# Expert feed-forward phase: packed expert codes in the page rows, one register load per group, and a deeper page pipeline with a third hidden buffer

A Trainium2 kernel in raw Bass, reviewed for correctness before it was run.

## The reference

~~~python
import numpy as np
import jax
import jax.numpy as jnp
def _softmax(x, axis=-1):
    return jax.nn.softmax(x, axis=axis)
def _gelu(x):
    return jax.nn.gelu(x, approximate=True)
def _silu(x):
    return jax.nn.silu(x)
def _sigmoid(x):
    return jax.nn.sigmoid(x)
def _layernorm(x, axis=-1, eps=1e-05):
    m = jnp.mean(x, axis=axis, keepdims=True)
    v = jnp.var(x, axis=axis, keepdims=True)
    return (x - m) / jnp.sqrt(v + eps)
def _scatter_add(tgt, idx, src, axis=0):
    return tgt.at[idx].add(src)
def _segment_sum(src, seg, n):
    return jax.ops.segment_sum(src, seg, n)
kernel_name = 'mk_metaformer_d1_conv_nchw256_r4_e692e5'
def setup_inputs(seed: int=0):
    np.random.seed(seed)
    _w = jnp.asarray
    def _rec_inputs():
        import jax
        import jax.numpy as jnp
        _gk = jax.random.key(seed)
        x = -0.0003929 + 0.9999 * jax.random.normal(jax.random.fold_in(_gk, 1), (16, 64, 32, 32), jnp.float32)
        return x
    x = _rec_inputs()
    def _L0_conv_setup():
        import jax, jax.numpy as jnp
        import numpy as np
        @jax.custom_vjp
        def bsign(x):
            return jnp.sign(x)
        def _bsign_fwd(x):
            return (jnp.sign(x), x)
        def _bsign_bwd(x, g):
            return (g * (jnp.abs(x) <= 1.0).astype(g.dtype),)
        bsign.defvjp(_bsign_fwd, _bsign_bwd)
        def _conv(x, w):
            return jax.lax.conv_general_dilated(x, w, window_strides=(1, 1), padding='VALID', dimension_numbers=('NCHW', 'OIHW', 'NCHW'))
        def _bn(x, gamma, beta, mean, var, eps=1e-05):
            inv = gamma * jax.lax.rsqrt(var + eps)
            return x * inv[None, :, None, None] + (beta - mean * inv)[None, :, None, None]
        def _pad(x):
            return jnp.pad(x, ((0, 0), (0, 0), (0, 1), (1, 1)))
        key = jax.random.key(seed)
        k0, k1, k2 = jax.random.split(key, 3)
        B, C, H, W = (16, 64, 32, 32)
        x = jax.random.normal(k0, (B, C, H, W), jnp.float32)
        w1 = jax.random.normal(k1, (C, C, 2, 3), jnp.float32) * 0.05
        w2 = jax.random.normal(k2, (C, C, 2, 3), jnp.float32) * 0.05
        ones = jnp.ones((C,), jnp.float32)
        zeros = jnp.zeros((C,), jnp.float32)
        return dict(x=x, w1=w1, gamma1=ones, beta1=zeros, mean1=zeros, var1=ones, w2=w2, gamma2=ones, beta2=zeros, mean2=zeros, var2=ones)
    _L0_conv_all = _L0_conv_setup()
    _L0_conv_in = {k: v for k, v in _L0_conv_all.items() if k in ('w1', 'gamma1', 'beta1', 'mean1', 'var1', 'w2', 'gamma2', 'beta2', 'mean2', 'var2')}
    del _L0_conv_all
    def _L0_ffn_setup():
        import jax, jax.numpy as jnp
        import numpy as np
        D_MODEL = 64
        N_EXPERTS = 16
        HIDDEN = 128
        SCALE = 0.02
        key = jax.random.key(seed)
        ks = jax.random.split(key, 5)
        x = jax.random.normal(ks[0], (4, 2048, D_MODEL), dtype=jnp.float32)
        gate_w = jax.random.normal(ks[1], (D_MODEL, N_EXPERTS), dtype=jnp.float32) * SCALE
        gate_b = jnp.zeros((N_EXPERTS,), dtype=jnp.float32)
        w1 = jax.random.normal(ks[2], (N_EXPERTS, D_MODEL, HIDDEN), dtype=jnp.float32) * SCALE
        w2 = jax.random.normal(ks[3], (N_EXPERTS, D_MODEL, HIDDEN), dtype=jnp.float32) * SCALE
        w3 = jax.random.normal(ks[4], (N_EXPERTS, HIDDEN, D_MODEL), dtype=jnp.float32) * SCALE
        return {'x': x, 'gate_w': gate_w, 'gate_b': gate_b, 'w1': w1, 'w2': w2, 'w3': w3}
    _L0_ffn_all = _L0_ffn_setup()
    _L0_ffn_in = {k: v for k, v in _L0_ffn_all.items() if k in ('gate_w', 'gate_b', 'w1', 'w2', 'w3')}
    del _L0_ffn_all
    return {'x': x, 'L0_conv_w1': _L0_conv_in['w1'], 'L0_conv_gamma1': _L0_conv_in['gamma1'], 'L0_conv_beta1': _L0_conv_in['beta1'], 'L0_conv_mean1': _L0_conv_in['mean1'], 'L0_conv_var1': _L0_conv_in['var1'], 'L0_conv_w2': _L0_conv_in['w2'], 'L0_conv_gamma2': _L0_conv_in['gamma2'], 'L0_conv_beta2': _L0_conv_in['beta2'], 'L0_conv_mean2': _L0_conv_in['mean2'], 'L0_conv_var2': _L0_conv_in['var2'], 'L0_ffn_gate_w': _L0_ffn_in['gate_w'], 'L0_ffn_gate_b': _L0_ffn_in['gate_b'], 'L0_ffn_w1': _L0_ffn_in['w1'], 'L0_ffn_w2': _L0_ffn_in['w2'], 'L0_ffn_w3': _L0_ffn_in['w3']}
def reference(x, L0_conv_w1, L0_conv_gamma1, L0_conv_beta1, L0_conv_mean1, L0_conv_var1, L0_conv_w2, L0_conv_gamma2, L0_conv_beta2, L0_conv_mean2, L0_conv_var2, L0_ffn_gate_w, L0_ffn_gate_b, L0_ffn_w1, L0_ffn_w2, L0_ffn_w3):
    import jax
    import jax.numpy as jnp
    def _L0_conv_ref(x, w1, gamma1, beta1, mean1, var1, w2, gamma2, beta2, mean2, var2):
        import jax, jax.numpy as jnp
        import numpy as np
        @jax.custom_vjp
        def bsign(x):
            return jnp.sign(x)
        def _bsign_fwd(x):
            return (jnp.sign(x), x)
        def _bsign_bwd(x, g):
            return (g * (jnp.abs(x) <= 1.0).astype(g.dtype),)
        bsign.defvjp(_bsign_fwd, _bsign_bwd)
        def _conv(x, w):
            return jax.lax.conv_general_dilated(x, w, window_strides=(1, 1), padding='VALID', dimension_numbers=('NCHW', 'OIHW', 'NCHW'))
        def _bn(x, gamma, beta, mean, var, eps=1e-05):
            inv = gamma * jax.lax.rsqrt(var + eps)
            return x * inv[None, :, None, None] + (beta - mean * inv)[None, :, None, None]
        def _pad(x):
            return jnp.pad(x, ((0, 0), (0, 0), (0, 1), (1, 1)))
        out = _pad(x)
        out = _conv(bsign(out), bsign(w1))
        out = jax.nn.relu(_bn(out, gamma1, beta1, mean1, var1))
        out = _pad(out)
        out = _conv(bsign(out), bsign(w2))
        out = _bn(out, gamma2, beta2, mean2, var2) + x
        return jax.nn.relu(out)
    def _L0_ffn_ref(x, gate_w, gate_b, w1, w2, w3):
        import jax, jax.numpy as jnp
        import numpy as np
        D_MODEL = 64
        N_EXPERTS = 16
        HIDDEN = 128
        SCALE = 0.02
        n_experts = w1.shape[0]
        logits = jnp.einsum('bsd,de->bse', x, gate_w) + gate_b
        probs = jax.nn.softmax(logits, axis=-1)
        top_probs, top_idx = jax.lax.top_k(probs, 2)
        top_probs = top_probs / jnp.sum(top_probs, axis=-1, keepdims=True)
        dispatch = jnp.sum(jax.nn.one_hot(top_idx, n_experts, dtype=x.dtype) * top_probs[..., None], axis=-2)
        h1 = jnp.einsum('bsd,edh->bseh', x, w1)
        h2 = jnp.einsum('bsd,edh->bseh', x, w2)
        hidden = jax.nn.silu(h1) * h2
        expert_out = jnp.einsum('bseh,eho->bseo', hidden, w3)
        return jnp.einsum('bseo,bse->bso', expert_out, dispatch)
    def _gn(v, G=32, eps=1e-05):
        B_, C_, H_, W_ = v.shape
        g = v.reshape(B_, G, C_ // G, H_, W_)
        m = jnp.mean(g, axis=(2, 3, 4), keepdims=True)
        s = jnp.var(g, axis=(2, 3, 4), keepdims=True)
        return ((g - m) / jnp.sqrt(s + eps)).reshape(v.shape)
    def _ln_c(v, eps=1e-06):
        m = jnp.mean(v, axis=1, keepdims=True)
        s = jnp.var(v, axis=1, keepdims=True)
        return (v - m) / jnp.sqrt(s + eps)
    def _ln_t(v, eps=1e-05):
        m = jnp.mean(v, axis=-1, keepdims=True)
        s = jnp.var(v, axis=-1, keepdims=True)
        return (v - m) / jnp.sqrt(s + eps)
    def _to_tokens(v):
        B_, C_, H_, W_ = v.shape
        return v.reshape(B_, C_, H_ * W_).transpose(0, 2, 1)
    def _from_tokens(t, like):
        B_, C_, H_, W_ = like.shape
        return t.transpose(0, 2, 1).reshape(B_, C_, H_, W_)
    x = x + _L0_conv_ref(_ln_c(x), L0_conv_w1, L0_conv_gamma1, L0_conv_beta1, L0_conv_mean1, L0_conv_var1, L0_conv_w2, L0_conv_gamma2, L0_conv_beta2, L0_conv_mean2, L0_conv_var2)
    t = _to_tokens(x)
    t = t + _L0_ffn_ref(_ln_t(t), L0_ffn_gate_w, L0_ffn_gate_b, L0_ffn_w1, L0_ffn_w2, L0_ffn_w3)
    x = _from_tokens(t, x)
    return x
_drawn_inputs = setup_inputs
def setup_inputs(seed=0):
    import zlib
    import numpy as np
    out = dict(_drawn_inputs(seed))
    spreads = {'L0_conv_gamma1': (1.0, 0.2),
     'L0_conv_beta1': (0.0, 0.1),
     'L0_conv_mean1': (0.0, 0.1),
     'L0_conv_var1': (1.0, 0.2),
     'L0_conv_gamma2': (1.0, 0.2),
     'L0_conv_beta2': (0.0, 0.8),
     'L0_conv_mean2': (0.0, 0.8),
     'L0_conv_var2': (1.0, 0.2),
     'L0_ffn_gate_b': (0.0, 0.8)}
    factors = {'L0_ffn_gate_w': 8.0, 'L0_ffn_w1': 8.0, 'L0_ffn_w2': 8.0, 'L0_ffn_w3': 8.0}
    for name, (base, spread) in spreads.items():
        noise = np.random.default_rng([zlib.crc32(name.encode()), seed]).standard_normal(out[name].shape)
        drawn = base * np.exp(spread * noise) if base else spread * noise
        out[name] = jnp.asarray(drawn.astype(out[name].dtype))
    for name, factor in factors.items():
        out[name] = (out[name] * factor).astype(out[name].dtype)
    return out
~~~

## The kernel before

This version passed the check below.

Parts that the change does not touch are left out, as marked.

~~~python
from contextlib import ExitStack
import concourse.bass as bass
from concourse import mybir
ALU = mybir.AluOpType
ACT = mybir.ActivationFunctionType
AX = mybir.AxisListType
F32 = mybir.dt.float32
F32R = mybir.dt.float32r
BF16 = mybir.dt.bfloat16
F16 = mybir.dt.float16
U32 = mybir.dt.uint32
I32 = mybir.dt.int32
P = 128
EPS_CONV_LN = 1e-6
EPS_TOKEN_LN = 1e-5
EPS_BN = 1e-5
MASKED = -3.0e38
LEAST_WEIGHT = 2.0 ** -30
EXPONENT_BITS = 0x7F800000
LINES = 20
PER_LINE = 4
def times(a, b):
    if a == 0 or b == 0:
        return 0
    return (0, 1, 2, 3)[1 + (a - 1 + b - 1) % 3]
def expert_on(line, place):
    if line >= 16:
        return 4 * (line - 16) + place
    return 4 * place + (times(line // 4, place) ^ (line % 4))
AT_OFFSET, AT_WEIGHT, AT_TOKEN, ROW = 64, 68, 72, 76
NOWHERE = 1 << 20
def metaformer_kernel(nc, x, w1, gamma1, beta1, mean1, var1, w2, gamma2, beta2, mean2, var2,
                      gate_w, gate_b, ffn_w1, ffn_w2, ffn_w3, out):
    B, C, H, W = x.shape
    E, D, HID = ffn_w1.shape
    _, _, KH, KW = w1.shape
    HW = H * W
    PAIRS = B // 2
    CW = 512
    CH = HW // CW
    ROWS = CW // W
    TPC = CW // P
    TILES = 2 * CH * TPC
    TOKENS = B * HW
    PAGES = TOKENS // P + LINES - 1
    BY = 4
    GROUPS = -(-PAGES // BY)
    STRIDE = 2 * D
    PAYLOADS = 3
    LOADS = 8
    OUTS = 4
    TAPS = [(i, j) for i in range(KH) for j in range(KW)]
    assert C == D == 64 and 2 * C == P and HID == P and CH == 2 and E == 16 and TILES == 16
    x_pairs = x.rearrange("(q two) c h w -> q (two c) (h w)", two=2)
    out_pairs = out.rearrange("(q two) c h w -> q (two c) (h w)", two=2)
    pages = nc.dram_tensor("pages", [GROUPS * BY * P, ROW], F32, kind="Internal").ap()
    results = nc.dram_tensor("results", [TOKENS, D], F32, kind="Internal").ap()
    with ExitStack() as ctx:
        def sb(name, shape, dt):
            return ctx.enter_context(nc.sbuf_tensor(name, shape, dt))
        def bank(name, cols=CW):
            return ctx.enter_context(nc.psum_tensor(name, [P, cols], F32))
        def sem(name):
            return ctx.enter_context(nc.semaphore(name))
# ... lines 65 to 83 left out
        first_rank = sb("first_rank", [P, E], F32)
        rank_int = sb("rank_int", [P, E], I32)
        place_int = sb("place_int", [P, 1], I32)
        place_bits = sb("place_bits", [P, 8], I32)
        place = sb("place", [P, 8], F32)
        counted = sb("counted", [P, 8], I32)
        counted_f = sb("counted_f", [P, 8], F32)
        on_line = sb("on_line", [P, LINES], F32)
        on_tile = sb("on_tile", [P, 8], F32)
        incident = sb("incident", [P, 8, LINES], BF16)
        codes = sb("codes", [P, LINES], F32)
        token_int = sb("token_int", [P, TILES], I32)
        both_eps = sb("both_eps", [P, 2], F32)
        up_raw = sb("up_raw", [P, 2, E, HID], F32)
        up_w = sb("up_w", [P, E, 2, 2, HID], F32R)
        down_raw = sb("down_raw", [P, E, D], F32)
        down_w = sb("down_w", [P, E, STRIDE], F16)
        blank = up_w[:, :, :, :, :].rearrange("p e a m h -> p (e a m h)").bitcast(F32)[:, 0:37 * ROW]
        blank = blank.rearrange("p (r w) -> p r w", w=ROW)
        largest = sb("largest", [P, 3], F32)
        largest_all = sb("largest_all", [P, 3], F32)
# ... lines 105 to 108 left out
        xc = sb("xc", [P, HW], F32)
        sq = sb("sq", [P, HW], F32)
        sq2 = sb("sq2", [P, HW], F32)
        var_eps = sb("var_eps", [P, 2, TILES], F32)
# ... lines 113 to 125 left out
        pick2 = sb("pick2", [P, TILES, E], F32)
        best = sb("best", [P, 4, TILES], F32)
        gap = sb("gap", [P, TILES], F32)
        gap_tanh = sb("gap_tanh", [P, TILES], F32)
        share = sb("share", [P, 2, TILES], F32)
        chosen = sb("chosen", [P, TILES, E], BF16)
        chosen_t = sb("chosen_t", [P, 2, P], BF16)
        by_y = sb("by_y", [P, TILES, PER_LINE], F32)
        line_hot = sb("line_hot", [P, TILES + 1, LINES], BF16)
        upright = sb("upright", [P, TILES], F32)
        coded = sb("coded", [P, TILES, LINES], F32)
        code = sb("code", [P, TILES], F32)
        code_int = sb("code_int", [P, TILES], I32)
        rank_old = sb("rank_old", [P, TILES, LINES], F32)
        slot = sb("slot", [P, TILES], F32)
        slot_int = [sb(f"slot_int{i}", [P, TILES], U32) for i in range(PAYLOADS)]
        payload = [sb(f"payload{i}", [P, TILES, ROW], F32) for i in range(PAYLOADS)]
        filled_int = sb("filled_int", [P, LINES], I32)
        left_int = sb("left_int", [P, LINES], I32)
        left_b = sb("left_b", [P, LINES], BF16)
        full = sb("full", [P, LINES], F32)
        begun = [sb(f"begun{i}", [P, LINES], F32) for i in range(2)]
        added = sb("added", [P, LINES], F32)
        summed = [sb(f"summed{i}", [P, 17 + LINES], F32) for i in range(2)]
        offset = sb("offset", [P, LINES], F32)
        base = sb("base", [P, LINES], F32)
        back = sb("back", [P, LINES], F32)
        base_old = sb("base_old", [P, LINES], F32)
        page_in = [sb(f"page_in{i}", [P, BY, ROW], F32) for i in range(LOADS)]
        xs = [sb(f"xs{i}", [P, CW], F32R) for i in range(2)]
        act_s = [sb(f"act_s{i}", [P, CW], F32) for i in range(2)]
        scaled = sb("scaled", [P, CW], F32)
        hidden = [sb(f"hidden{i}", [P, CW], F32) for i in range(2)]
        hidden_hi = [sb(f"hidden_hi{i}", [P, CW], F16) for i in range(2)]
        hidden_lo = [sb(f"hidden_lo{i}", [P, CW], F16) for i in range(2)]
        low_sum = [sb(f"low_sum{i}", [P, BY, D], F32) for i in range(2)]
        result = [sb(f"result{i}", [P, BY, D], F32) for i in range(LOADS)]
        result_in = [up_w[:, 2 * q:2 * q + 2, :, :, :].rearrange("p e a m h -> p (e a m h)").bitcast(F32)
                     .rearrange("p (t d) -> p t d", d=D) for q in range(PAIRS)]
        out_sb = [up_raw[:, i // 2, 8 * (i % 2):8 * (i % 2) + 8, :].rearrange("p e h -> p (e h)") for i in range(OUTS)]
        up = [bank(f"up{i}", 2 * CW) for i in range(2)]
        turn = [bank(f"turn{i}") for i in range(2)]
        small = bank("small")
        lines = bank("lines")
        cen = [up[0][:, c * CW:(c + 1) * CW] for c in range(CH)]
        cv = [up[1][:, c * CW:(c + 1) * CW] for c in range(CH)]
        var_ps = [small[:, n * TILES:(n + 1) * TILES] for n in range(2)]
        gate_ps = small[:, 32:32 + TILES * E]
# ... lines 174 to 196 left out
        scattered = [sem(f"scattered{i}") for i in range(PAYLOADS)]
        page_loaded = [sem(f"page_loaded{i}") for i in range(LOADS)]
        rows_turned, xs_hi_ready, xs_ready = sem("rows_turned"), sem("xs_hi_ready"), sem("xs_ready")
        up_ready, silu_done, hidden_done = sem("up_ready"), sem("silu_done"), sem("hidden_done")
        hidden_turned, hi_done, lo_done = sem("hidden_turned"), sem("hi_done"), sem("lo_done")
        down_done, low_read, result_ready = sem("down_done"), sem("low_read"), sem("result_ready")
        returned = [sem(f"returned{i}") for i in range(LOADS)]
        result_loaded = [sem(f"result_loaded{q}") for q in range(PAIRS)]
        back_ready, back_read = sem("back_ready"), sem("back_read")
        stored = [sem(f"stored{i}") for i in range(OUTS)]
        PM_IDENT, PM_MEAN, PM_GATE, PM_TABLES, PM_BN = 3, 8, 11, 36, 37
        DM_CENTER, DM_ZEROS, DM_TWICE, DM_EPS, DM_ALL = 5, 8, 10, 12, 15
        WM_LARGEST, WM_SCALED, WM_ALL = 4, 13, 14
        block = ctx.enter_context(nc.Block())
        def cols(c):
            return slice(c * CW, (c + 1) * CW)
        def pages_of(g):
            return min(BY, PAGES - BY * g)
        last_down = {BY * g + pages_of(g) + 3: g for g in range(GROUPS)}
        @block.sync
        def _(sp):
            def load(q):
                if q >= 2:
                    sp.wait_ge(x2_ready, CH * (q - 1))
                sp.dma_start(x_in[q % 2][:, :], x_pairs[q]).then_inc(x_loaded[q % 2], 16)
            load(0)
            sp.dma_start(conv_raw[0:C, :], w1.rearrange("o c i j -> o (c i j)")).then_inc(conv_in, 16)
            sp.dma_start(conv_raw[C:P, :], w2.rearrange("o c i j -> o (c i j)")).then_inc(conv_in, 16)
            for i, v in enumerate((gamma1, beta1, mean1, var1, gamma2, beta2, mean2, var2)):
                sp.dma_start(bn_rows[i:i + 1, :], v.rearrange("(one c) -> one c", one=1)).then_inc(bn_in, 16)
            sp.wait_ge(pool_made, PM_GATE)
# ... lines 228 to 234 left out
            load(1)
            for m, w in enumerate((ffn_w1, ffn_w2)):
                for half in range(2):
                    sp.dma_start(up_raw[half * D:(half + 1) * D, m, :, :],
# ... lines 239 to 242 left out
            for i in range(PAYLOADS):
                sp.wait_ge(scattered[i], 16 * TILES * len(range(i, PAIRS, PAYLOADS)))
            for g in range(GROUPS):
                n = pages_of(g)
                if g >= LOADS:
                    sp.wait_ge(returned[g % LOADS], 16 * BY * (g // LOADS))
                sp.dma_start(page_in[g % LOADS][:, 0:n, :],
                             pages[g * BY * P:(g * BY + n) * P, :].rearrange("(n p) w -> p n w", p=P))\
                    .then_inc(page_loaded[g % LOADS], 16)
            for i in range(LOADS):
                sp.wait_ge(returned[i], 16 * sum(pages_of(g) for g in range(i, GROUPS, LOADS)))
            for q in range(PAIRS):
                sp.dma_start(result_in[q],
# ... lines 256 to 260 left out
        def _(pool):
# ... lines 262 to 288 left out
            for l in range(LINES):
                number = sum(expert_on(l, j) << (4 * j) for j in range(PER_LINE))
                pool.memset(codes[:, l:l + 1], float(number)).then_inc(pool_made, 1)
            pool.wait_ge(dve_made, DM_EPS)
            pool.tensor_tensor(bn_tmp[:, :, 0:1], bn_tmp[:, :, 0:1],
                               minus_half[:, 0:2].unsqueeze(2), ALU.pow).then_inc(pool_made, 1)
            pool.wait_ge(blanked, 64)
            def scatter(q, part):
# ... lines 297 to 333 left out
            for n in range(PAGES):
# ... lines 335 to 337 left out
                pool.indirect_dma_start(
                    out=results, out_offset=bass.IndirectOffsetOnAxis(
                        ap=page_in[g % LOADS][:, k, AT_TOKEN:AT_TOKEN + 1].bitcast(U32), axis=0),
                    in_=result[g % LOADS][:, k, :], in_offset=None,
                    bounds_check=TOKENS - 1, oob_is_err=False).then_inc(returned[g % LOADS], 16)
        @block.scalar
        def _(act):
# ... lines 345 to 357 left out
            def square(c, q):
                if q and c == 0:
                    act.wait_ge(var_ready, q)
                act.activation(sq[:, cols(c)], cen[c], ACT.Square).then_inc(squared, 1)
            def copy(c, q):
                if q and c == 0:
# ... lines 364 to 451 left out
            def rows_high(g):
                act.wait_ge(rows_turned, g + 1)
                if g >= 2:
                    act.wait_ge(up_ready, BY * (g - 1))
                width = pages_of(g) * P
                act.activation(xs[g % 2][0:D, 0:width], small[0:D, 0:width], ACT.Copy).then_inc(xs_hi_ready, 1)
            def silu(n):
                act.wait_ge(up_ready, n + 1)
                if n >= 2:
                    act.wait_ge(hidden_done, n - 1)
                gates = up[n % 2][:, :].rearrange("p (j m h) -> p j m h", j=PER_LINE, m=2)[:, :, 0, :]
                last = act.activation(act_s[n % 2][:, :].rearrange("p (j h) -> p j h", j=PER_LINE), gates, ACT.Silu)
                if n % 2 == 1:
                    g, k = n // BY, n % BY
                    if n >= 3:
                        act.wait_ge(hidden_done, n - 1)
                    for j in range(PER_LINE):
                        last = act.activation(scaled[:, j * HID:(j + 1) * HID],
                                              up[1][:, (2 * j + 1) * HID:(2 * j + 2) * HID], ACT.Copy,
                                              scale=page_in[g % LOADS][:, k, AT_WEIGHT + j:AT_WEIGHT + j + 1])
                last.then_inc(silu_done, 1)
            def hidden_high(n):
                act.wait_ge(hidden_turned, n + 1)
                if n >= 2:
                    act.wait_ge(down_done, n - 1)
                act.activation(hidden_hi[n % 2][:, :], turn[n % 2][:, :], ACT.Copy).then_inc(hi_done, 1)
            def low_copy(g):
                n = pages_of(g)
                act.wait_ge(down_done, BY * g + n)
                if g >= 2:
                    act.wait_ge(result_ready, g - 1)
                both = lines[:, :].rearrange("p (n a d) -> p n a d", n=BY, a=2)
                act.activation(low_sum[g % 2][:, 0:n, :], both[:, 0:n, 1, :], ACT.Copy).then_inc(low_read, 1)
            rows_high(0)
            for n in range(PAGES + 4):
                if n in last_down:
                    low_copy(last_down[n])
                if n < PAGES:
                    silu(n)
                if 0 <= n - 2 < PAGES:
                    hidden_high(n - 2)
                if n % BY == 2 and n // BY + 1 < GROUPS:
                    rows_high(n // BY + 1)
            for q in range(PAIRS):
                act.wait_ge(back_read, CH * (q + 1))
                act.dma_start(out_pairs[q], out_sb[q % OUTS]).then_inc(stored[q % OUTS], 16)
        @block.tensor
        def _(pe):
            def transpose_taps():
                pe.wait_ge(taps_signed, 2)
                turned_taps = turn[0][:, :].bitcast(BF16)
                for t in range(len(TAPS)):
                    last = pe.transpose(turned_taps[:, t * P:(t + 1) * P],
                                        conv_sign[:, t, :, :].rearrange("p a c -> p (a c)"), ident_b[:, :])
                last.then_inc(taps_turned, 1)
            def transpose_batch_norms():
                pe.wait_ge(dve_made, DM_TWICE)
                pe.transpose(turn[1][:, 0:8], bn_twice[:, :, :].rearrange("v a c -> v (a c)"), ident[0:8, 0:8])\
                    .then_inc(bn_turned, 1)
            def center(c, q):
# ... lines 512 to 515 left out
                for half in range(2):
                    at = slice(c * CW + half * CW // 2, c * CW + (half + 1) * CW // 2)
                    last = pe.matmul(cen[c][:, half * CW // 2:(half + 1) * CW // 2], center_mat[:, :],
                                     x_in[q % 2][:, at], start=True, stop=True)
                last.then_inc(centered, 1)
            def center2(c, q):
                pe.wait_ge(copied, CH * q + c + 1)
                pe.wait_ge(x2_ready, CH * q + c + 1)
                for half in range(2):
                    at = slice(c * CW + half * CW // 2, c * CW + (half + 1) * CW // 2)
                    last = pe.matmul(cen[c][:, half * CW // 2:(half + 1) * CW // 2], center_mat[:, :],
                                     x2[:, q, at], start=True, stop=True)
                last.then_inc(centered2, 1)
            def conv(which, c, q):
                if which == 0:
                    if c == 0:
                        pe.wait_ge(signed, CH * (q + 1) + 1)
                    if q:
                        pe.wait_ge(conv2_read, CH * (q - 1) + c + 1)
                else:
                    pe.wait_ge(conv1_read, CH * (q + 1))
                image = (sign1, sign2)[which]
                for t, (i, j) in enumerate(TAPS):
                    last = pe.matmul(cv[c], conv_w[:, which, t, :],
                                     image[:, c * ROWS + i:(c + 1) * ROWS + i, j:j + W],
                                     start=(t == 0), stop=(t == len(TAPS) - 1))
                last.then_inc((conv1_ready, conv2_ready)[which], 1)
            def variance(n, q):
                pe.wait_ge((squared, squared2)[n], CH * (q + 1))
                if n == 0 and q:
                    pe.wait_ge(gate_read, q)
                if n == 1:
# ... lines 548 to 592 left out
            def rank(q):
                pe.wait_ge(hot_ready, q + 1)
                pe.matmul(rank_ps, upper_b[:, :], line_hot[:, :, :], start=True, stop=False, skip_group_check=True)
                pe.matmul(rank_ps, ident_b[:, :], left_b[:, :].unsqueeze(1).to_broadcast([P, TILES + 1, LINES]),
                          start=False, stop=False, skip_group_check=True)
                for s in range(1, TILES + 1):
# ... lines 599 to 602 left out
            for t in range(PAIRS + 1):
# ... lines 604 to 631 left out
                if front:
# ... lines 633 to 635 left out
                    for c in range(CH):
                        turn_channels(c, q)
                    if q == 0:
                        pe.wait_ge(gate_in, 48)
                    gate(q)
            def turn_rows(g):
                pe.wait_ge(page_loaded[g % LOADS], 16 * (g // LOADS + 1))
                if g:
                    pe.wait_ge(xs_ready, g)
                for k in range(pages_of(g)):
                    last = pe.transpose(small[0:D, k * P:(k + 1) * P], page_in[g % LOADS][:, k, 0:D], ident[:, :])
                last.then_inc(rows_turned, 1)
            def experts_of(n):
                g, k = n // BY, n % BY
                _, values = nc.values_load_multi_w_load_instructions(
                    page_in[g % LOADS][0:1, k, AT_OFFSET:AT_OFFSET + PER_LINE].bitcast(I32),
                    engines=[mybir.EngineType.PE], min_val=0, max_val=(E - 1) * STRIDE,
                    skip_runtime_bounds_check_because="every row's offsets are masked to an expert's number when made")
                return values
            def up_product(n, experts):
                g, k = n // BY, n % BY
                pe.wait_ge(xs_ready, g + 1)
                if n >= 2:
                    pe.wait_ge(hidden_done, n - 1)
                weights = up_w[:, :, :, :, :].rearrange("p e a m h -> p (e a m h)")
                for j, e in enumerate(experts):
                    target = up[n % 2][:, 2 * j * HID:2 * (j + 1) * HID]
                    pe.matmul(target, xs[g % 2][:, k * P:(k + 1) * P], weights[:, bass.ds(e * 4, 2 * HID)],
                              start=True, stop=False)
                    last = pe.matmul(target, xs[g % 2][:, k * P:(k + 1) * P], weights[:, bass.ds(e * 4 + 2 * HID, 2 * HID)],
                                     start=False, stop=True)
                last.then_inc(up_ready, 1)
            def turn_hidden(n):
                pe.wait_ge(hidden_done, n + 1)
                if n >= 2:
                    pe.wait_ge(lo_done, n - 1)
                for j in range(PER_LINE):
                    last = pe.transpose(turn[n % 2][:, j * P:(j + 1) * P], hidden[n % 2][:, j * P:(j + 1) * P],
                                        ident[:, :])
                last.then_inc(hidden_turned, 1)
            def down_product(n, experts):
                pe.wait_ge(lo_done, n + 1)
                g, k = n // BY, n % BY
                if k == 0 and g:
                    pe.wait_ge(result_ready, g)
                weights = down_w[:, :, :].rearrange("p e w -> p (e w)")
                at = k * 2 * D
                for j, e in enumerate(experts):
                    pe.matmul(lines[:, at:at + 2 * D], hidden_hi[n % 2][:, j * P:(j + 1) * P],
                              weights[:, bass.ds(e, 2 * D)], start=(j == 0), stop=False, skip_group_check=True)
                    last = pe.matmul(lines[:, at:at + D], hidden_lo[n % 2][:, j * P:(j + 1) * P],
                                     weights[:, bass.ds(e, D)], start=False, stop=(j == PER_LINE - 1),
                                     skip_group_check=True)
                last.then_inc(down_done, 1)
            pe.wait_ge(lo_made, 3)
            turn_rows(0)
            experts = {}
            for n in range(PAGES + 3):
                if n < PAGES:
                    experts[n] = experts_of(n)
                    up_product(n, experts[n])
                if 0 <= n - 2 < PAGES:
                    turn_hidden(n - 2)
                if n % BY == 1 and n // BY + 1 < GROUPS:
                    turn_rows(n // BY + 1)
                if 0 <= n - 3 < PAGES:
                    down_product(n - 3, experts.pop(n - 3))
            for q in range(PAIRS):
                pe.wait_ge(result_loaded[q], 16)
                for c in range(CH):
                    if q >= 2:
                        pe.wait_ge(back_read, CH * (q - 2) + c + 1)
                    for t in range(TPC):
                        j = c * TPC + t
                        last = pe.transpose(up[q % 2][:, c * CW + t * P:c * CW + (t + 1) * P],
                                            result_in[q][:, 2 * j:2 * j + 2, :].rearrange("p a d -> p (a d)"),
                                            ident[:, :])
                    last.then_inc(back_ready, 1)
        @block.vector
        def _(dve):
            dve.memset(warm[:, :], 0.0).then_inc(dve_made, 1)
            dve.memset(blank, 0.0).then_inc(tables_made, 1)
            dve.wait_ge(tables_made, 1)
            dve.memset(blank[:, :, AT_TOKEN:AT_TOKEN + 1].bitcast(I32), NOWHERE).then_inc(tables_made, 1)
            dve.wait_ge(pool_made, PM_MEAN - 1)
            dve.tensor_copy(ident_b[:, :], ident[:, :]).then_inc(dve_made, 1)
            dve.tensor_tensor(center_mat[:, :], ident[:, :], mean_mat[:, :], ALU.subtract).then_inc(dve_made, 1)
            for n, eps in enumerate((EPS_CONV_LN, EPS_TOKEN_LN)):
                dve.memset(both_eps[:, n:n + 1], eps).then_inc(dve_made, 1)
            for zeroed in (sign1[:, :, :], sign2[:, :, :], conv_w[:, :, :, :]):
# ... lines 726 to 729 left out
            def batch_norms(part):
                if part == 0:
                    dve.wait_ge(bn_in, 16 * 8)
                    dve.tensor_copy(bn_twice[:, :, :], bn_rows[:, :].unsqueeze(1).to_broadcast([8, 2, C]))\
                        .then_inc(dve_made, 1)
                    return
                if part == 1:
                    dve.wait_ge(bn_turned, 1)
                    dve.tensor_copy(bn_raw[:, :], turn[1][:, 0:8]).then_inc(dve_made, 1)
                    dve.wait_ge(dve_made, DM_TWICE + 1)
                    dve.tensor_scalar(bn_tmp[:, :, 0:1], raw[:, :, 3:4], EPS_BN, None, ALU.add).then_inc(dve_made, 1)
                    return
                dve.wait_ge(pool_made, PM_BN)
                dve.tensor_tensor(bn[:, :, 0:1], bn_tmp[:, :, 0:1], raw[:, :, 0:1], ALU.mult).then_inc(dve_made, 1)
# ... lines 744 to 748 left out
            def place_taps():
                dve.wait_ge(taps_turned, 1)
                dve.wait_ge(dve_made, DM_ZEROS)
                turned_taps = turn[0][:, :].bitcast(BF16)[:, 0:len(TAPS) * P]
                turned_taps = turned_taps.rearrange("p (t k o) -> p t k o", t=len(TAPS), k=2)
                for half in range(2):
# ... lines 755 to 758 left out
            def make_tables():
# ... lines 760 to 770 left out
                dve.tensor_copy(counted_f[:, :], counted[:, :]).then_inc(tables_made, 1)
                dve.tensor_scalar(place_bits[:, 0:1], place_int[:, :], 3, None, ALU.bitwise_and).then_inc(tables_made, 1)
                dve.tensor_scalar(place_bits[:, 4:5], place_int[:, :], 2, 3, ALU.logical_shift_right, ALU.bitwise_and)\
                    .then_inc(tables_made, 1)
# ... lines 775 to 844 left out
            def x_norm(c, q):
                dve.wait_ge(norm_ready, CH * q + c + 1)
                dve.wait_ge(copied, CH * q + c + 1)
                dve.tensor_tensor(x_ln[:, cols(c)], turn[c][:, :], xc[:, cols(c)], ALU.mult).then_inc(x_ln_ready, 1)
            def conv2(c, q):
                dve.wait_ge(conv2_ready, CH * q + c + 1)
# ... lines 851 to 883 left out
            def first_choice(q):
# ... lines 885 to 888 left out
                then(dve.tensor_tensor(logits[:, :, :], logits[:, :, :],
                                       gate_bias[:, :].unsqueeze(1).to_broadcast([P, TILES, E]), ALU.add))
                settled()
                top_one(0, pick1)
# ... lines 893 to 898 left out
            def shares(q):
# ... lines 900 to 909 left out
                points = pick1[:, :, :].rearrange("p t (x y) -> p t x y", y=4)
                then(dve.tensor_reduce(payload[q % PAYLOADS][:, :, AT_WEIGHT:AT_WEIGHT + PER_LINE], points, AX.X,
                                       ALU.add))
                then(dve.tensor_reduce(by_y[:, :, :], points.rearrange("p t x y -> p t y x"), AX.X, ALU.add))
# ... lines 914 to 918 left out
            def line_parts(q):
                rows = payload[q % PAYLOADS]
                dve.wait_ge(hot_ready, q + 1)
                then(dve.tensor_reduce(upright[:, :], line_hot[:, 0:TILES, 16:LINES], AX.X, ALU.max))
                then(dve.tensor_tensor(coded[:, :, :], line_hot[:, 0:TILES, :],
                                       codes[:, :].unsqueeze(1).to_broadcast([P, TILES, LINES]), ALU.mult))
                settled(1)
                then(dve.copy_predicated(rows[:, :, AT_WEIGHT:AT_WEIGHT + PER_LINE],
                                         spread(upright[:, :].bitcast(U32), PER_LINE), by_y[:, :, :]))
                settled(1)
                then(dve.tensor_reduce(code[:, :], coded[:, :, :], AX.X, ALU.add))
                settled()
                then(dve.tensor_copy(code_int[:, :], code[:, :]))
                settled()
                at = rows[:, :, AT_OFFSET:AT_OFFSET + PER_LINE].bitcast(I32)
                for j in range(PER_LINE):
                    shift = 7 - 4 * j
                    then(dve.tensor_scalar(at[:, :, j], code_int[:, :], abs(shift), 15 * STRIDE,
                                           ALU.logical_shift_left if shift > 0 else ALU.logical_shift_right,
                                           ALU.bitwise_and))
                then(dve.tensor_scalar(rows[:, :, AT_TOKEN:AT_TOKEN + 1].bitcast(I32), token_int[:, :].unsqueeze(2),
                                       q * TILES * P, None, ALU.add))
            def paging(q):
                total = rank_ps[:, TILES, :]
                was, now = begun[q % 2], begun[(q + 1) % 2]
                dve.wait_ge(ranks_ready, q + 1)
                then(dve.tensor_copy(filled_int[:, :], total))
                settled()
                then(dve.tensor_scalar(left_int[:, :], filled_int[:, :], P - 1, None, ALU.bitwise_and))
                settled()
                then(dve.tensor_tensor(full[:, :], filled_int[:, :], left_int[:, :], ALU.subtract))
                then(dve.tensor_scalar(now[:, :], left_int[:, :], 0.0, None, ALU.is_gt))
# ... lines 951 to 955 left out
                settled()
                for k, shift in enumerate((1, 2, 4, 8, 16)):
                    then(dve.tensor_tensor(summed[(k + 1) % 2][:, 16:], summed[k % 2][:, 16:],
                                           summed[k % 2][:, 16 - shift:17 + LINES - shift], ALU.add))
                    settled()
                then(dve.scalar_tensor_tensor(out=offset[:, :], in0=was[:, :], scalar=-float(P),
# ... lines 962 to 974 left out
            def slots(q):
                def each(a):
                    return a[:, :].unsqueeze(1).to_broadcast([P, TILES, LINES])
                rank = rank_ps[:, 0:TILES, :]
                then(dve.scalar_tensor_tensor(out=rank_old[:, :, :], in0=rank, scalar=float(P), in1=each(back),
                                              op0=ALU.is_lt, op1=ALU.mult))
                settled()
                then(dve.tensor_tensor(rank_old[:, :, :], rank_old[:, :, :], rank, ALU.add))
                settled()
                then(dve.tensor_tensor(rank_old[:, :, :], rank_old[:, :, :], each(offset), ALU.add))
                settled()
                then(dve.tensor_tensor(rank_old[:, :, :], rank_old[:, :, :], line_hot[:, 0:TILES, :], ALU.mult))
# ... lines 987 to 1028 left out
                    for m in range(3):
                        find_largest(m)
                if q == 4:
                    scale_weights()
            def rows_low(g):
                width = pages_of(g) * P
                dve.wait_ge(xs_hi_ready, g + 1)
                dve.tensor_tensor(xs[g % 2][D:P, 0:width], small[0:D, 0:width], xs[g % 2][0:D, 0:width].bitcast(F32),
                                  ALU.subtract).then_inc(xs_ready, 1)
            def hide(n):
                g, k = n // BY, n % BY
                dve.wait_ge(silu_done, n + 1)
                if n >= 2:
                    dve.wait_ge(hidden_turned, n - 1)
                if n % 2 == 1:
                    dve.tensor_tensor(hidden[n % 2][:, :], scaled[:, :], act_s[n % 2][:, :], ALU.mult)\
                        .then_inc(hidden_done, 1)
                    return
                values = up[n % 2][:, :].rearrange("p (j m h) -> p j m h", j=PER_LINE, m=2)[:, :, 1, :]
                for j in range(PER_LINE):
                    at = slice(j * HID, (j + 1) * HID)
                    last = dve.scalar_tensor_tensor(
                        out=hidden[n % 2][:, at], in0=values[:, j, :],
                        scalar=page_in[g % LOADS][:, k, AT_WEIGHT + j:AT_WEIGHT + j + 1],
                        in1=act_s[n % 2][:, at], op0=ALU.mult, op1=ALU.mult)
                last.then_inc(hidden_done, 1)
            def hidden_low(n):
                dve.wait_ge(hi_done, n + 1)
                dve.tensor_tensor(hidden_lo[n % 2][:, :], turn[n % 2][:, :], hidden_hi[n % 2][:, :], ALU.subtract)\
                    .then_inc(lo_done, 1)
            def add_halves(g):
                n = pages_of(g)
                dve.wait_ge(low_read, g + 1)
                if g >= LOADS:
                    dve.wait_ge(returned[g % LOADS], 16 * BY * (g // LOADS))
                both = lines[:, :].rearrange("p (n a d) -> p n a d", n=BY, a=2)
                dve.tensor_tensor(result[g % LOADS][:, 0:n, :], both[:, 0:n, 0, :], low_sum[g % 2][:, 0:n, :],
                                  ALU.add).then_inc(result_ready, 1)
            rows_low(0)
            for n in range(PAGES + 4):
                if n in last_down:
                    add_halves(last_down[n])
                if n < PAGES:
                    hide(n)
                if 0 <= n - 2 < PAGES:
                    hidden_low(n - 2)
                if n % BY == 2 and n // BY + 1 < GROUPS:
                    rows_low(n // BY + 1)
            for q in range(PAIRS):
                for c in range(CH):
                    dve.wait_ge(back_ready, CH * q + c + 1)
                    if c == 0 and q >= OUTS:
                        dve.wait_ge(stored[q % OUTS], 16 * (q // OUTS))
                    dve.scalar_tensor_tensor(out=out_sb[q % OUTS][:, cols(c)], in0=up[q % 2][:, cols(c)],
                                             scalar=unscale[:, 1:2], in1=x2[:, q, cols(c)],
                                             op0=ALU.mult, op1=ALU.add).then_inc(back_read, 1)
_INS = ["x", "L0_conv_w1", "L0_conv_gamma1", "L0_conv_beta1", "L0_conv_mean1", "L0_conv_var1",
        "L0_conv_w2", "L0_conv_gamma2", "L0_conv_beta2", "L0_conv_mean2", "L0_conv_var2",
        "L0_ffn_gate_w", "L0_ffn_gate_b", "L0_ffn_w1", "L0_ffn_w2", "L0_ffn_w3"]
def kernel(**inputs):
    import numpy as _np
    import concourse.bacc as _bacc
    from concourse import mybir as _mybir
    from concourse.bass_utils import run_bass_kernel_spmd as _run
    nc = _bacc.Bacc("TRN2", target_bir_lowering=False, num_devices=1)
    arrays, args = {}, []
    for name in _INS:
        a = _np.ascontiguousarray(inputs[name])
        arrays[f"in_{name}"] = a
        args.append(nc.dram_tensor(f"in_{name}", a.shape, _mybir.dt.from_np(a.dtype), kind="ExternalInput").ap())
    shape = arrays["in_x"].shape
    args.append(nc.dram_tensor("out_0", shape, _mybir.dt.float32, kind="ExternalOutput").ap())
    metaformer_kernel(nc, *args)
    r = _run(nc, [arrays], core_ids=[0])
    return r.results[0]["out_0"]
~~~

## The change

The change shortens the tensor engine's critical path in the paged expert phase. Each row carries one 16-bit code instead of four ready offsets, so the PE loads registers once per group of four pages and derives each expert's weight offset with a shift and a mask. The down product now runs four pages behind the up product, and the high and low splits of the hidden values run three behind. A third hidden buffer, laid over the idle `sq`, lets the vector engine run ahead of the PE's transposes. The row shrinks from 76 to 72 words and the vector engine loses four instructions per pair.

~~~diff
--- before.py
+++ after.py
@@ -26,9 +26,9 @@
 def expert_on(line, place):
     if line >= 16:
         return 4 * (line - 16) + place
     return 4 * place + (times(line // 4, place) ^ (line % 4))
-AT_OFFSET, AT_WEIGHT, AT_TOKEN, ROW = 64, 68, 72, 76
+AT_CODE, AT_WEIGHT, AT_TOKEN, ROW = 64, 65, 69, 72
 NOWHERE = 1 << 20
 def metaformer_kernel(nc, x, w1, gamma1, beta1, mean1, var1, w2, gamma2, beta2, mean2, var2,
                       gate_w, gate_b, ffn_w1, ffn_w2, ffn_w3, out):
     B, C, H, W = x.shape
@@ -48,8 +48,9 @@
     STRIDE = 2 * D
     PAYLOADS = 3
     LOADS = 8
     OUTS = 4
+    LAG = 4
     TAPS = [(i, j) for i in range(KH) for j in range(KW)]
     assert C == D == 64 and 2 * C == P and HID == P and CH == 2 and E == 16 and TILES == 16
     x_pairs = x.rearrange("(q two) c h w -> q (two c) (h w)", two=2)
     out_pairs = out.rearrange("(q two) c h w -> q (two c) (h w)", two=2)
@@ -134,9 +135,8 @@
         line_hot = sb("line_hot", [P, TILES + 1, LINES], BF16)
         upright = sb("upright", [P, TILES], F32)
         coded = sb("coded", [P, TILES, LINES], F32)
         code = sb("code", [P, TILES], F32)
-        code_int = sb("code_int", [P, TILES], I32)
         rank_old = sb("rank_old", [P, TILES, LINES], F32)
         slot = sb("slot", [P, TILES], F32)
         slot_int = [sb(f"slot_int{i}", [P, TILES], U32) for i in range(PAYLOADS)]
         payload = [sb(f"payload{i}", [P, TILES, ROW], F32) for i in range(PAYLOADS)]
@@ -154,9 +154,9 @@
         page_in = [sb(f"page_in{i}", [P, BY, ROW], F32) for i in range(LOADS)]
         xs = [sb(f"xs{i}", [P, CW], F32R) for i in range(2)]
         act_s = [sb(f"act_s{i}", [P, CW], F32) for i in range(2)]
         scaled = sb("scaled", [P, CW], F32)
-        hidden = [sb(f"hidden{i}", [P, CW], F32) for i in range(2)]
+        hidden = [sb(f"hidden{i}", [P, CW], F32) for i in range(2)] + [sq[:, 0:CW]]
         hidden_hi = [sb(f"hidden_hi{i}", [P, CW], F16) for i in range(2)]
         hidden_lo = [sb(f"hidden_lo{i}", [P, CW], F16) for i in range(2)]
         low_sum = [sb(f"low_sum{i}", [P, BY, D], F32) for i in range(2)]
         result = [sb(f"result{i}", [P, BY, D], F32) for i in range(LOADS)]
@@ -211,9 +211,9 @@
         def cols(c):
             return slice(c * CW, (c + 1) * CW)
         def pages_of(g):
             return min(BY, PAGES - BY * g)
-        last_down = {BY * g + pages_of(g) + 3: g for g in range(GROUPS)}
+        last_down = {BY * g + pages_of(g) + LAG: g for g in range(GROUPS)}
         @block.sync
         def _(sp):
             def load(q):
                 if q >= 2:
@@ -482,15 +482,15 @@
                     act.wait_ge(result_ready, g - 1)
                 both = lines[:, :].rearrange("p (n a d) -> p n a d", n=BY, a=2)
                 act.activation(low_sum[g % 2][:, 0:n, :], both[:, 0:n, 1, :], ACT.Copy).then_inc(low_read, 1)
             rows_high(0)
-            for n in range(PAGES + 4):
+            for n in range(PAGES + LAG + 1):
                 if n in last_down:
                     low_copy(last_down[n])
+                if 0 <= n - 3 < PAGES:
+                    hidden_high(n - 3)
                 if n < PAGES:
                     silu(n)
-                if 0 <= n - 2 < PAGES:
-                    hidden_high(n - 2)
                 if n % BY == 2 and n // BY + 1 < GROUPS:
                     rows_high(n // BY + 1)
             for q in range(PAIRS):
                 act.wait_ge(back_read, CH * (q + 1))
@@ -644,63 +644,67 @@
                     pe.wait_ge(xs_ready, g)
                 for k in range(pages_of(g)):
                     last = pe.transpose(small[0:D, k * P:(k + 1) * P], page_in[g % LOADS][:, k, 0:D], ident[:, :])
                 last.then_inc(rows_turned, 1)
-            def experts_of(n):
-                g, k = n // BY, n % BY
+            def codes_of(g):
                 _, values = nc.values_load_multi_w_load_instructions(
-                    page_in[g % LOADS][0:1, k, AT_OFFSET:AT_OFFSET + PER_LINE].bitcast(I32),
-                    engines=[mybir.EngineType.PE], min_val=0, max_val=(E - 1) * STRIDE,
-                    skip_runtime_bounds_check_because="every row's offsets are masked to an expert's number when made")
+                    page_in[g % LOADS][0:1, 0:pages_of(g), AT_CODE:AT_CODE + 1].bitcast(I32),
+                    engines=[mybir.EngineType.PE], min_val=0, max_val=2 ** 16 - 1,
+                    skip_runtime_bounds_check_because="a code is four expert numbers of four bits each")
                 return values
-            def up_product(n, experts):
+            def offset_of(word, j, stride):
+                up = stride.bit_length() - 1 - 4 * j
+                return ((word << up) if up > 0 else (word >> -up)) & (15 * stride)
+            def up_product(n):
                 g, k = n // BY, n % BY
                 pe.wait_ge(xs_ready, g + 1)
                 if n >= 2:
                     pe.wait_ge(hidden_done, n - 1)
                 weights = up_w[:, :, :, :, :].rearrange("p e a m h -> p (e a m h)")
-                for j, e in enumerate(experts):
+                for j in range(PER_LINE):
+                    e = offset_of(words[n], j, 4 * HID)
                     target = up[n % 2][:, 2 * j * HID:2 * (j + 1) * HID]
-                    pe.matmul(target, xs[g % 2][:, k * P:(k + 1) * P], weights[:, bass.ds(e * 4, 2 * HID)],
+                    pe.matmul(target, xs[g % 2][:, k * P:(k + 1) * P], weights[:, bass.ds(e, 2 * HID)],
                               start=True, stop=False)
-                    last = pe.matmul(target, xs[g % 2][:, k * P:(k + 1) * P], weights[:, bass.ds(e * 4 + 2 * HID, 2 * HID)],
+                    last = pe.matmul(target, xs[g % 2][:, k * P:(k + 1) * P], weights[:, bass.ds(e + 2 * HID, 2 * HID)],
                                      start=False, stop=True)
                 last.then_inc(up_ready, 1)
             def turn_hidden(n):
                 pe.wait_ge(hidden_done, n + 1)
                 if n >= 2:
                     pe.wait_ge(lo_done, n - 1)
                 for j in range(PER_LINE):
-                    last = pe.transpose(turn[n % 2][:, j * P:(j + 1) * P], hidden[n % 2][:, j * P:(j + 1) * P],
+                    last = pe.transpose(turn[n % 2][:, j * P:(j + 1) * P], hidden[n % 3][:, j * P:(j + 1) * P],
                                         ident[:, :])
                 last.then_inc(hidden_turned, 1)
-            def down_product(n, experts):
+            def down_product(n):
                 pe.wait_ge(lo_done, n + 1)
                 g, k = n // BY, n % BY
                 if k == 0 and g:
                     pe.wait_ge(result_ready, g)
                 weights = down_w[:, :, :].rearrange("p e w -> p (e w)")
                 at = k * 2 * D
-                for j, e in enumerate(experts):
+                for j in range(PER_LINE):
+                    e = offset_of(words[n], j, STRIDE)
                     pe.matmul(lines[:, at:at + 2 * D], hidden_hi[n % 2][:, j * P:(j + 1) * P],
                               weights[:, bass.ds(e, 2 * D)], start=(j == 0), stop=False, skip_group_check=True)
                     last = pe.matmul(lines[:, at:at + D], hidden_lo[n % 2][:, j * P:(j + 1) * P],
                                      weights[:, bass.ds(e, D)], start=False, stop=(j == PER_LINE - 1),
                                      skip_group_check=True)
                 last.then_inc(down_done, 1)
             pe.wait_ge(lo_made, 3)
             turn_rows(0)
-            experts = {}
-            for n in range(PAGES + 3):
+            words = list(codes_of(0))
+            for n in range(PAGES + LAG):
                 if n < PAGES:
-                    experts[n] = experts_of(n)
-                    up_product(n, experts[n])
+                    up_product(n)
+                if n % BY == 1 and n // BY + 1 < GROUPS:
+                    turn_rows(n // BY + 1)
+                    words.extend(codes_of(n // BY + 1))
                 if 0 <= n - 2 < PAGES:
                     turn_hidden(n - 2)
-                if n % BY == 1 and n // BY + 1 < GROUPS:
-                    turn_rows(n // BY + 1)
-                if 0 <= n - 3 < PAGES:
-                    down_product(n - 3, experts.pop(n - 3))
+                if 0 <= n - LAG < PAGES:
+                    down_product(n - LAG)
             for q in range(PAIRS):
                 pe.wait_ge(result_loaded[q], 16)
                 for c in range(CH):
                     if q >= 2:
@@ -927,16 +931,9 @@
                                          spread(upright[:, :].bitcast(U32), PER_LINE), by_y[:, :, :]))
                 settled(1)
                 then(dve.tensor_reduce(code[:, :], coded[:, :, :], AX.X, ALU.add))
                 settled()
-                then(dve.tensor_copy(code_int[:, :], code[:, :]))
-                settled()
-                at = rows[:, :, AT_OFFSET:AT_OFFSET + PER_LINE].bitcast(I32)
-                for j in range(PER_LINE):
-                    shift = 7 - 4 * j
-                    then(dve.tensor_scalar(at[:, :, j], code_int[:, :], abs(shift), 15 * STRIDE,
-                                           ALU.logical_shift_left if shift > 0 else ALU.logical_shift_right,
-                                           ALU.bitwise_and))
+                then(dve.tensor_copy(rows[:, :, AT_CODE:AT_CODE + 1].bitcast(I32), code[:, :].unsqueeze(2)))
                 then(dve.tensor_scalar(rows[:, :, AT_TOKEN:AT_TOKEN + 1].bitcast(I32), token_int[:, :].unsqueeze(2),
                                        q * TILES * P, None, ALU.add))
             def paging(q):
                 total = rank_ps[:, TILES, :]
@@ -1037,19 +1034,19 @@
                                   ALU.subtract).then_inc(xs_ready, 1)
             def hide(n):
                 g, k = n // BY, n % BY
                 dve.wait_ge(silu_done, n + 1)
-                if n >= 2:
-                    dve.wait_ge(hidden_turned, n - 1)
+                if n >= 3:
+                    dve.wait_ge(hidden_turned, n - 2)
                 if n % 2 == 1:
-                    dve.tensor_tensor(hidden[n % 2][:, :], scaled[:, :], act_s[n % 2][:, :], ALU.mult)\
+                    dve.tensor_tensor(hidden[n % 3][:, :], scaled[:, :], act_s[n % 2][:, :], ALU.mult)\
                         .then_inc(hidden_done, 1)
                     return
                 values = up[n % 2][:, :].rearrange("p (j m h) -> p j m h", j=PER_LINE, m=2)[:, :, 1, :]
                 for j in range(PER_LINE):
                     at = slice(j * HID, (j + 1) * HID)
                     last = dve.scalar_tensor_tensor(
-                        out=hidden[n % 2][:, at], in0=values[:, j, :],
+                        out=hidden[n % 3][:, at], in0=values[:, j, :],
                         scalar=page_in[g % LOADS][:, k, AT_WEIGHT + j:AT_WEIGHT + j + 1],
                         in1=act_s[n % 2][:, at], op0=ALU.mult, op1=ALU.mult)
                 last.then_inc(hidden_done, 1)
             def hidden_low(n):
@@ -1064,15 +1061,15 @@
                 both = lines[:, :].rearrange("p (n a d) -> p n a d", n=BY, a=2)
                 dve.tensor_tensor(result[g % LOADS][:, 0:n, :], both[:, 0:n, 0, :], low_sum[g % 2][:, 0:n, :],
                                   ALU.add).then_inc(result_ready, 1)
             rows_low(0)
-            for n in range(PAGES + 4):
+            for n in range(PAGES + LAG + 1):
                 if n in last_down:
                     add_halves(last_down[n])
+                if 0 <= n - 3 < PAGES:
+                    hidden_low(n - 3)
                 if n < PAGES:
                     hide(n)
-                if 0 <= n - 2 < PAGES:
-                    hidden_low(n - 2)
                 if n % BY == 2 and n // BY + 1 < GROUPS:
                     rows_low(n // BY + 1)
             for q in range(PAIRS):
                 for c in range(CH):
~~~

## The check

The check is the build for the chip, then a run in the instruction-level simulator with its race detector on. The run must end, and the outputs must be finite and agree with the reference within bounds. The ways it can end:

A. it passes
B. a data race: two accesses to the same memory (SBUF, PSUM or DRAM) that nothing orders, a PSUM bank conflict among them
C. a semaphore race: a wait that different increments can meet, or an increment or clear that is not ordered with a wait and can change what the wait sees
D. deadlock or hang: instructions wait on each other for ever, whether the build finds the cycle, the simulator stops, or the run times out
E. NaN or inf turns up in an output or on the way
F. wrong values: finite, but they differ from the reference by more than the check allows
G. a read of memory that was never written or still holds another tile's data, or an access out of bounds
H. the build refuses the kernel: no space, an operand or instruction that the hardware rules do not allow, or a check of the builder such as low-precision accumulation
I. the chip stops the program with an error

## The review, before the run

Sizes: PAGES = 147, GROUPS = 37, and the last group has 3 pages. Let U be the up product, S silu, H hide, T the hidden transpose, HH and HL the high and low split, and D the down product. In trip i the PE runs U(i), T(i-2), D(i-4). ACT runs HH(i-3), S(i) and DVE runs HL(i-3), H(i).

**hidden, three buffers.** H(n) writes `hidden[n % 3]` and T(n) reads it. The reuse guard `dve.wait_ge(hidden_turned, n - 2)` for n >= 3 means T(n-3) is done, which is exact. T waits `hidden_done` n+1.

**hidden[2] over `sq`.** `sq` is float32 and wide enough. Its visible user in the first phase is ACT's `square`, whose results the PE's `variance` consumes. H(2) waits `silu_done` 3, S(2) waits `up_ready` 3, and U(2) follows every variance matmul on the PE. No visible phase-two code touches `sq`.

**turn.** T(m) waits `lo_done` m-1, so HL(m-2) is done, and that had waited for HH(m-2). No bank is written while it is read, and the two readers are serial.

**hidden_hi and hidden_lo, still two each.** HH(m) waits `down_done` m-1, so D(m-2) has finished reading. HL(m) waits `hi_done` m+1 and inherits that guarantee.

**up, act_s, scaled.** U(n), S(n) and the odd-page scaling all wait `hidden_done` n-1. These guards are unchanged and do not depend on the lag.

**lines.** D(4g) waits `result_ready` g. `last_down` maps trip 4g+8 to g, and 151 to the last group. `range(PAGES + LAG + 1)` reaches 151, and PE trip 150 issues D(146). No key collides.

**Deadlock.** The tight point is D(4g) in PE trip 4g+4. It needs add_halves(g-1), first in DVE trip 4g+4. That needs low_copy(g-1), first in ACT trip 4g+4, which needs D(4g-1) from PE trip 4g+3. H(i) needs T(i-3) from PE trip i-1. T(i-2) needs HL(i-4) from DVE trip i-1. HH(i-3) needs T(i-3) and D(i-5), both from PE trip i-1. No cycle appears, and the tail drains.

**Codes.** `codes_of(g)` follows `turn_rows(g)`, which waited on `page_loaded`. The slot is reloaded only after `returned`, long after the registers were filled. `words` grows at n = 4g+1, before U(4g+4) uses the new entries, and 36·4 + 3 = 147 entries match. At most about 11 words are live at once, against 16 register values before.

**Offset arithmetic.** For stride 512 the shifts are 9, 5, 1, -3 with mask 7680. For stride 128 they are 7, 3, -1, -5 with mask 1920. Each puts nibble j at the stride, as the old vector code did. The largest column end is 7680 + 256 + 256 = 8192, exactly the width of `up_w`. A code is at most 65535, exact in float32, so the copy to int32 is exact. The local `up` in `offset_of` shadows the bank list `up` only inside `offset_of`, not in `up_product`.

**Row layout.** Code 64, weights 65–68, token 69, width 72. `blank` needs 37·72 = 2664 of 8192 words. The visible users go by name. Blank rows give code 0 and token NOWHERE, as before. Padding columns 70–71 depend on unshown initialisation, which served 73–75 before.

**DVE chain.** `settled()` stands between the reduce into `code` and the copy into the row. The copy has matching [P, 16, 1] shapes.

**Least trusted place.** The load in `codes_of` takes a strided [1, 4, 1] pattern where a contiguous [1, 4] was used. The offset is now a shift-and-mask expression inside `bass.ds`, whose bound must come from the mask. If the builder rejects either, the build fails. Bass expressions are meant to lower to register operations, and nothing shown forbids these.

A 0.76, B 0.04, C 0.02, D 0.03, E 0.01, F 0.03, G 0.03, H 0.07, I 0.01

Forecast: A

## The result

The version passed the check.

## An earlier try

An earlier version of this change read memory that it had not written, or went out of bounds:

~~~text
RuntimeError: Attempt to read data for sbuf tensor payload0 (id: 83) accessed memory that's partially uninitialized
~~~

From that version to this one:

~~~diff
--- before.py
+++ after.py
@@ -21,19 +21,19 @@
 PER_LINE = 4
 def times(a, b):
     if a == 0 or b == 0:
         return 0
     return (0, 1, 2, 3)[1 + (a - 1 + b - 1) % 3]
 def expert_on(line, place):
     if line >= 16:
         return 4 * (line - 16) + place
     return 4 * place + (times(line // 4, place) ^ (line % 4))
-AT_CODE, AT_WEIGHT, AT_TOKEN, ROW = 64, 68, 72, 76
+AT_CODE, AT_WEIGHT, AT_TOKEN, ROW = 64, 65, 69, 72
 NOWHERE = 1 << 20
 def metaformer_kernel(nc, x, w1, gamma1, beta1, mean1, var1, w2, gamma2, beta2, mean2, var2,
                       gate_w, gate_b, ffn_w1, ffn_w2, ffn_w3, out):
     B, C, H, W = x.shape
     E, D, HID = ffn_w1.shape
     _, _, KH, KW = w1.shape
     HW = H * W
     PAIRS = B // 2
     CW = 512
~~~

## Which parts matter

Each of these was run through the same check:

- the change without its part at lines 138 to 215 (from `code_int = sb("code_int", [P, TILES], I32)`) of the kernel before: was refused by the build ("IndexError: list index out of range /   line 1099, in kernel: metaformer_kernel(nc, *args) /   line 499, in metaformer_kernel: @block.tensor")
- the change without its part at lines 1041 to 1074 (from `if n >= 2:`) of the kernel before: failed with a data race ("RaceCondition: Single-core race (core 0) / READ(hidden0) without proper synchronization with prior op WRITE(hidden0) which is DVE instruction #574, but this READ is only synchronized with DVE instructions through #573. / Prior Instruction I-22439 : DVE TensorScalarPtr wait:S[hidden_turned]>=3 out=[dt.float32@hidden0_set:[[512, 128], [1, 128]]] in=[dt.float32@up0_set+128:[[1024, 128], [1, 128]], dt.float32@page_in1_set+65:[[288, 128], [1, 1]], dt.float32@act_s0_set:[[512, 128], [1, 128]]] op0=AluOpType.mult reverse0=False op1=AluOpType.mult reverse1=False")

## Why

The change holds because each reused buffer has a guard matched to its new distance, and because every word of a row that gets copied is written. One earlier try and two runs with a part left out mark where the margin is thin.

**Row layout.** The earlier try kept `AT_CODE, AT_WEIGHT, AT_TOKEN, ROW = 64, 68, 72, 76`. Four offset words had become one code word, so nothing in the printed code wrote columns 65 to 67. The run stopped on `sbuf tensor payload0` as "partially uninitialized". The only difference in the passing version is `64, 65, 69, 72`: code 64, weights 65–68 and token 69 leave no hole. Columns 70 and 71 are written by lines left out, if at all; the pass shows only that nothing objected to them.

**The third hidden buffer.** H(n) writes `hidden[n % 3]` and the transpose T(n) reads `hidden[n % 3]`. The last reader of that buffer is T(n-3), and `dve.wait_ge(hidden_turned, n - 2)` waits for n-2 transposes, which are T(0) to T(n-3).

The run without the vector engine's part kept `hidden[n % 2]`, the wait on n-1 and the old DVE loop, while the PE read modulo 3. The flagged write waits `S[hidden_turned]>=3`, so n-1 = 3 and n = 4. Its scalar is at `page_in1_set+65`, the first weight of the first page in group 1, which is also n = 4. H(4) then wrote buffer 4 % 2 = 0, while T(3) read 3 % 3 = 0. T(3) waits only for H(3) and HL(1), so nothing ordered it with H(4). The detector reported that write on `hidden0`; the message does not name the read, which T(3) fits.

The run without lines 138 to 215 lost the extra list entry `+ [sq[:, 0:CW]]`. The build then failed with `IndexError: list index out of range` in the tensor block, which fits `hidden[n % 3]` on a list of two. That part also holds the new `last_down`, so this run decides nothing about `last_down` by itself.

**Laying the buffer over `sq`.** H(2) waits for S(2), which waits for U(2). U(2) comes on the PE after the variance products that wait on `squared`. The full version raised no race, left-out lines included.

**Two-deep buffers.** HH(m) waits `down_done` m-1, so D(m-2) has finished with `hidden_hi[m % 2]`. HL(m) waits `hi_done` m+1 and inherits that for `hidden_lo`. T(m) waits `lo_done` m-1, so HL(m-2) has left the `turn` bank. These counts follow page numbers, so the longer lag does not change them.

**Progress and tail.** D(4g) runs in PE trip 4g+4 and waits `result_ready` g. That comes from add_halves(g-1), at the head of DVE trip 4g+4. Its low_copy(g-1) heads ACT trip 4g+4 and needs D(4g-1) from PE trip 4g+3.

The last group has three pages, so its key is 144 + 3 + 4 = 151, and `range(PAGES + LAG + 1)` ends at 151. A loop left at `PAGES + 4` ends at 150 and would never emit that group's copy or sum. No run isolates this.

**Codes and offsets.** 36 groups of four words plus three give 147, one per page. `words.extend(codes_of(n // BY + 1))` runs at n = 4g+1, before U(4g+4) needs them. For stride 512 the shifts are 9, 5, 1 and -3 with mask 7680; for stride 128 they are 7, 3, -1 and -5 with mask 1920. A code is at most 65535, exact in float32. The pass confirms that the strided register load and the expressions inside `bass.ds` build and give the right values.

The evidence does not settle how tight the lag of four is, whether the reordering within the ACT and DVE loops was needed, or how much time is saved.

## On a chip

The weight offsets are now computed from a register word with `skip_runtime_bounds_check_because`. The Trainium skill's SBUF page says that a start address held in a register is not checked for alignment by the ISA assert or the compiler back end; here the offset counts whole elements and the mask `15 * stride` keeps it inside the tensor, which rests on the code. No chip run and no timing is shown, so the speed gain is open.

## The review in hindsight

The forecast was right. The deciding step was counting each guard against the modulus of its buffer: "The reuse guard `dve.wait_ge(hidden_turned, n - 2)` for n >= 3 means T(n-3) is done, which is exact." The run without the vector engine's part shows that the change races when that engine keeps the old modulus and wait. The count of key 151 and the count of 147 words closed the tail and the register lists.

The row layout deserved more weight. The review listed "Code 64, weights 65–68, token 69, width 72" and worried only about padding columns 70–71. It did not say what an unwritten hole between the columns would do. The earlier try failed there, with three unwritten words between the code and the weights. The place it trusted least, the strided load and the shift-and-mask offset, was accepted by the build.

## What to carry to other kernels

When a record loses fields, list every column that is still copied whole and find its writer; a hole left where the old fields stood is an unwritten read, as the earlier try showed. When a buffer ring grows from two to three, change the writer's modulus, the reader's modulus, the allocation and the reuse wait together: a missing slot failed the build, and an old modulus and wait on one engine raced. Re-derive each reuse wait as the number of reads that must have finished, not as a copied offset.
